# Rescheduling the weight preparation of the layer-0 attention heads (scale, split, square, norm and load steps) inside each unit, with `scale_wv` made a step of its own

A Trainium2 kernel in raw Bass, reviewed for correctness before it was run.

## The reference

~~~python
import numpy as np
import jax
import jax.numpy as jnp
def _softmax(x, axis=-1):
    return jax.nn.softmax(x, axis=axis)
def _gelu(x):
    return jax.nn.gelu(x, approximate=True)
def _silu(x):
    return jax.nn.silu(x)
def _sigmoid(x):
    return jax.nn.sigmoid(x)
def _layernorm(x, axis=-1, eps=1e-05):
    m = jnp.mean(x, axis=axis, keepdims=True)
    v = jnp.var(x, axis=axis, keepdims=True)
    return (x - m) / jnp.sqrt(v + eps)
def _scatter_add(tgt, idx, src, axis=0):
    return tgt.at[idx].add(src)
def _segment_sum(src, seg, n):
    return jax.ops.segment_sum(src, seg, n)
kernel_name = 'mk_sandwich_d2_jaxref_r8_2c8213'
def setup_inputs(seed: int=0):
    np.random.seed(seed)
    _w = jnp.asarray
    def _L0_attn_setup():
        import jax, jax.numpy as jnp
        import numpy as np
        DIM = 256
        HEAD_DIM = 128
        NUM_HEADS = 16
        BATCH = 2
        SEQ = 256
        key = jax.random.key(seed)
        k1, k2, k3 = jax.random.split(key, 3)
        qkv_out = (NUM_HEADS + 2 * NUM_HEADS) * HEAD_DIM
        x = jax.random.normal(k1, (BATCH, SEQ, DIM), dtype=jnp.float32)
        w_qkv = jax.random.normal(k2, (qkv_out, DIM), dtype=jnp.float32) * (1.0 / np.sqrt(DIM))
        w_out = jax.random.normal(k3, (DIM, NUM_HEADS * HEAD_DIM), dtype=jnp.float32) * (1.0 / np.sqrt(NUM_HEADS * HEAD_DIM))
        return {'x': x, 'w_qkv': w_qkv, 'w_out': w_out}
    _L0_attn_in = _L0_attn_setup()
    def _L0_ffn_setup():
        import jax, jax.numpy as jnp
        import numpy as np
        D_MODEL = 256
        D_EXPERT = 1024
        EPS = 1e-08
        def ternary_quant(w):
            scale = jnp.mean(jnp.abs(w)) + EPS
            q = jnp.clip(jnp.round(w / scale), -1.0, 1.0) * scale
            return w + jax.lax.stop_gradient(q - w)
        key = jax.random.key(seed)
        k_x, k_up, k_gate, k_down = jax.random.split(key, 4)
        std_in = 1.0 / np.sqrt(D_MODEL)
        std_exp = 1.0 / np.sqrt(D_EXPERT)
        return {'x': jax.random.normal(k_x, (4, 256, D_MODEL), dtype=jnp.float32), 'W_up': jax.random.normal(k_up, (D_EXPERT, D_MODEL), dtype=jnp.float32) * std_in, 'W_gate': jax.random.normal(k_gate, (D_EXPERT, D_MODEL), dtype=jnp.float32) * std_in, 'W_down': jax.random.normal(k_down, (D_MODEL, D_EXPERT), dtype=jnp.float32) * std_exp}
    _L0_ffn_in = _L0_ffn_setup()
    def _L1_attn_setup():
        import jax, jax.numpy as jnp
        import numpy as np
        N_HEAD = 16
        W_SCALE = 0.02
        def _mla_forward(x, Wdq, Wuq, Wdkv, Wuk, Wuv, Wo):
            B, T, C = x.shape
            nh = N_HEAD
            hs = C // nh
            Lkv = Wdkv.shape[0]
            k_eff = (Wdq.T @ Wuq.T @ Wuk).reshape(nh, hs, Lkv)
            v_eff = (Wuv.T @ Wo.T).reshape(Lkv, nh, hs).transpose(1, 0, 2)
            c_kv = x @ Wdkv.T
            q = (x @ Wdq.T @ Wuq.T).reshape(B, T, nh, hs).transpose(0, 2, 1, 3)
            q_lat = jnp.einsum('bhtd,hdl->bhtl', q, k_eff)
            scores = jnp.einsum('bhtl,bsl->bhts', q_lat, c_kv) / jnp.sqrt(jnp.float32(hs))
            causal = jnp.tril(jnp.ones((T, T), dtype=bool))
            scores = jnp.where(causal[None, None, :, :], scores, jnp.finfo(scores.dtype).min)
            attn = jax.nn.softmax(scores, axis=-1)
            ctx = jnp.einsum('bhts,bsl->bhtl', attn, c_kv)
            y = jnp.einsum('bhtl,hld->bhtd', ctx, v_eff)
            y = y.transpose(0, 2, 1, 3).reshape(B, T, C)
            return (y, c_kv)
        def _reference_tuple_inner(x, Wdq, Wuq, Wdkv, Wuk, Wuv, Wo):
            y, updated_kv_cache = _mla_forward(x, Wdq, Wuq, Wdkv, Wuk, Wuv, Wo)
            return (y, updated_kv_cache)
        key = jax.random.key(seed)
        ks = jax.random.split(key, 7)
        B, T, C, Lq, Lkv = (2, 256, 256, 64, 64)
        x = jax.random.normal(ks[0], (B, T, C), dtype=jnp.float32)
        Wdq = jax.random.normal(ks[1], (Lq, C), dtype=jnp.float32) * W_SCALE
        Wuq = jax.random.normal(ks[2], (C, Lq), dtype=jnp.float32) * W_SCALE
        Wdkv = jax.random.normal(ks[3], (Lkv, C), dtype=jnp.float32) * W_SCALE
        Wuk = jax.random.normal(ks[4], (C, Lkv), dtype=jnp.float32) * W_SCALE
        Wuv = jax.random.normal(ks[5], (C, Lkv), dtype=jnp.float32) * W_SCALE
        Wo = jax.random.normal(ks[6], (C, C), dtype=jnp.float32) * W_SCALE
        return {'x': x, 'Wdq': Wdq, 'Wuq': Wuq, 'Wdkv': Wdkv, 'Wuk': Wuk, 'Wuv': Wuv, 'Wo': Wo}
    _L1_attn_in = _L1_attn_setup()
    def _L1_ffn_setup():
        import jax, jax.numpy as jnp
        import numpy as np
        HIDDEN = 256
        INTER = 688
        LUT_SIZE = 16
        def _ghost_linear(x, idx, lut):
            w = lut[idx]
            return jnp.einsum('bsh,oh->bso', x, w)
        key = jax.random.key(seed)
        k_x, k_lut, k_g, k_u, k_d = jax.random.split(key, 5)
        x = jax.random.normal(k_x, (2, 512, HIDDEN), dtype=jnp.float32)
        lut = jax.random.normal(k_lut, (LUT_SIZE,), dtype=jnp.float32) * 0.02
        gate_idx = jax.random.randint(k_g, (INTER, HIDDEN), 0, LUT_SIZE, dtype=jnp.int32)
        up_idx = jax.random.randint(k_u, (INTER, HIDDEN), 0, LUT_SIZE, dtype=jnp.int32)
        down_idx = jax.random.randint(k_d, (HIDDEN, INTER), 0, LUT_SIZE, dtype=jnp.int32)
        return {'x': x, 'lut': lut, 'gate_idx': gate_idx, 'up_idx': up_idx, 'down_idx': down_idx}
    _L1_ffn_in = _L1_ffn_setup()
    _d = {'L0_attn_x': _L0_attn_in['x'], 'L0_attn_w_qkv': _L0_attn_in['w_qkv'], 'L0_attn_w_out': _L0_attn_in['w_out'], 'L0_ffn_W_up': _L0_ffn_in['W_up'], 'L0_ffn_W_gate': _L0_ffn_in['W_gate'], 'L0_ffn_W_down': _L0_ffn_in['W_down'], 'L1_attn_Wdq': _L1_attn_in['Wdq'], 'L1_attn_Wuq': _L1_attn_in['Wuq'], 'L1_attn_Wdkv': _L1_attn_in['Wdkv'], 'L1_attn_Wuk': _L1_attn_in['Wuk'], 'L1_attn_Wuv': _L1_attn_in['Wuv'], 'L1_attn_Wo': _L1_attn_in['Wo'], 'L1_ffn_lut': _L1_ffn_in['lut'], 'L1_ffn_gate_idx': _L1_ffn_in['gate_idx'], 'L1_ffn_up_idx': _L1_ffn_in['up_idx'], 'L1_ffn_down_idx': _L1_ffn_in['down_idx']}
    _x0 = _d['L0_attn_x']
    _d['L0_attn_x'] = jax.random.normal(jax.random.fold_in(jax.random.key(seed), 1), (1, 1024, 256), dtype=_x0.dtype)
    del _x0
    return _d
def reference(L0_attn_x, L0_attn_w_qkv, L0_attn_w_out, L0_ffn_W_up, L0_ffn_W_gate, L0_ffn_W_down, L1_attn_Wdq, L1_attn_Wuq, L1_attn_Wdkv, L1_attn_Wuk, L1_attn_Wuv, L1_attn_Wo, L1_ffn_lut, L1_ffn_gate_idx, L1_ffn_up_idx, L1_ffn_down_idx):
    def _L0_attn_ref(x, w_qkv, w_out):
        import jax, jax.numpy as jnp
        import numpy as np
        DIM = 256
        HEAD_DIM = 128
        NUM_HEADS = 16
        BATCH = 2
        SEQ = 256
        B, S, _ = x.shape
        H, D = (NUM_HEADS, HEAD_DIM)
        qkv = (x @ w_qkv.T).reshape(B, S, 3 * H, D)
        q = qkv[:, :, :H]
        k = qkv[:, :, H:2 * H]
        v = qkv[:, :, 2 * H:]
        scale = 1.0 / jnp.sqrt(jnp.asarray(D, dtype=x.dtype))
        logits = jnp.einsum('bqhd,bkhd->bhqk', q, k) * scale
        weights = jax.nn.softmax(logits.astype(jnp.float32), axis=-1).astype(logits.dtype)
        combined = jnp.einsum('bhqk,bkhd->bqhd', weights, v).reshape(B, S, H * D)
        return combined @ w_out.T
    def _L0_ffn_ref(x, W_up, W_gate, W_down):
        import jax, jax.numpy as jnp
        import numpy as np
        D_MODEL = 256
        D_EXPERT = 1024
        EPS = 1e-08
        def ternary_quant(w):
            scale = jnp.mean(jnp.abs(w)) + EPS
            q = jnp.clip(jnp.round(w / scale), -1.0, 1.0) * scale
            return w + jax.lax.stop_gradient(q - w)
        wu = ternary_quant(W_up)
        wg = ternary_quant(W_gate)
        wd = ternary_quant(W_down)
        up = jnp.einsum('bsd,ed->bse', x, wu)
        gate = jnp.einsum('bsd,ed->bse', x, wg)
        hidden = jax.nn.silu(up) * gate
        return jnp.einsum('bse,de->bsd', hidden, wd)
    def _L1_attn_ref(x, Wdq, Wuq, Wdkv, Wuk, Wuv, Wo):
        import jax, jax.numpy as jnp
        import numpy as np
        N_HEAD = 16
        W_SCALE = 0.02
        def _mla_forward(x, Wdq, Wuq, Wdkv, Wuk, Wuv, Wo):
            B, T, C = x.shape
            nh = N_HEAD
            hs = C // nh
            Lkv = Wdkv.shape[0]
            k_eff = (Wdq.T @ Wuq.T @ Wuk).reshape(nh, hs, Lkv)
            v_eff = (Wuv.T @ Wo.T).reshape(Lkv, nh, hs).transpose(1, 0, 2)
            c_kv = x @ Wdkv.T
            q = (x @ Wdq.T @ Wuq.T).reshape(B, T, nh, hs).transpose(0, 2, 1, 3)
            q_lat = jnp.einsum('bhtd,hdl->bhtl', q, k_eff)
            scores = jnp.einsum('bhtl,bsl->bhts', q_lat, c_kv) / jnp.sqrt(jnp.float32(hs))
            causal = jnp.tril(jnp.ones((T, T), dtype=bool))
            scores = jnp.where(causal[None, None, :, :], scores, jnp.finfo(scores.dtype).min)
            attn = jax.nn.softmax(scores, axis=-1)
            ctx = jnp.einsum('bhts,bsl->bhtl', attn, c_kv)
            y = jnp.einsum('bhtl,hld->bhtd', ctx, v_eff)
            y = y.transpose(0, 2, 1, 3).reshape(B, T, C)
            return (y, c_kv)
        def _reference_tuple_inner(x, Wdq, Wuq, Wdkv, Wuk, Wuv, Wo):
            y, updated_kv_cache = _mla_forward(x, Wdq, Wuq, Wdkv, Wuk, Wuv, Wo)
            return (y, updated_kv_cache)
        return _reference_tuple_inner(x, Wdq, Wuq, Wdkv, Wuk, Wuv, Wo)[0]
    def _L1_ffn_ref(x, lut, gate_idx, up_idx, down_idx):
        import jax, jax.numpy as jnp
        import numpy as np
        HIDDEN = 256
        INTER = 688
        LUT_SIZE = 16
        def _ghost_linear(x, idx, lut):
            w = lut[idx]
            return jnp.einsum('bsh,oh->bso', x, w)
        gate = _ghost_linear(x, gate_idx, lut)
        up = _ghost_linear(x, up_idx, lut)
        h = jax.nn.silu(gate) * up
        return _ghost_linear(h, down_idx, lut)
    x = L0_attn_x
    x = x + _layernorm(_L0_attn_ref(_layernorm(x, axis=-1), L0_attn_w_qkv, L0_attn_w_out), axis=-1)
    x = x + _layernorm(_L0_ffn_ref(_layernorm(x, axis=-1), L0_ffn_W_up, L0_ffn_W_gate, L0_ffn_W_down), axis=-1)
    x = x + _layernorm(_L1_attn_ref(_layernorm(x, axis=-1), L1_attn_Wdq, L1_attn_Wuq, L1_attn_Wdkv, L1_attn_Wuk, L1_attn_Wuv, L1_attn_Wo), axis=-1)
    x = x + _layernorm(_L1_ffn_ref(_layernorm(x, axis=-1), L1_ffn_lut, L1_ffn_gate_idx, L1_ffn_up_idx, L1_ffn_down_idx), axis=-1)
    return x
_drawn_inputs = setup_inputs
def setup_inputs(seed=0):
    import zlib
    import numpy as np
    out = dict(_drawn_inputs(seed))
    spreads = {}
    factors = {'L1_attn_Wdq': 8.0, 'L1_attn_Wuq': 8.0, 'L1_attn_Wuk': 8.0}
    for name, (base, spread) in spreads.items():
        noise = np.random.default_rng([zlib.crc32(name.encode()), seed]).standard_normal(out[name].shape)
        drawn = base * np.exp(spread * noise) if base else spread * noise
        out[name] = jnp.asarray(drawn.astype(out[name].dtype))
    for name, factor in factors.items():
        out[name] = (out[name] * factor).astype(out[name].dtype)
    return out
~~~

## The kernel before

This version passed the check below.

Parts that the change does not touch are left out, as marked.

~~~python
from contextlib import ExitStack
import concourse.bass as bass
from concourse import mybir
F32 = mybir.dt.float32
F32R = mybir.dt.float32r
I32 = mybir.dt.int32
BF16 = mybir.dt.bfloat16
F16 = mybir.dt.float16
ALU = mybir.AluOpType
ACT = mybir.ActivationFunctionType
AX = mybir.AxisListType
P = 128
NT = 8
D = 256
H0 = 16
NU = 2 * H0
NE = 1024
NI = 688
NIP = 768
LN_EPS = 1e-5
Q_EPS = 1e-8
SCALE0 = 128.0 ** -0.5
NEG = -(2.0 ** 100)
E_UP = 2.0 ** 15
NE_RING = 3
# ... lines 26 to 38 left out
class Waits:
    def __init__(self, engine):
        self.engine, self.passed = engine, {}
    def wait_ge(self, sem, value):
        if self.passed.get(sem.name, 0) < value:
            self.passed[sem.name] = value
            self.engine.wait_ge(sem, value)
# ... lines 46 to 51 left out
def unit(u):
    if u >= NU - 4:
        return H0 - 2 + u % 2, u % 4 // 2
    return u // 2, u % 2
def cuts(w):
# ... lines 57 to 59 left out
def merge(a, b):
# ... lines 61 to 63 left out
    while a or b:
        if a and (not b or done_a * sb <= done_b * sa):
            done_a += a[0][0]
            todo.append(a.pop(0))
        else:
            done_b += b[0][0]
            todo.append(b.pop(0))
    return todo
def steps_of(todo):
    return [f for c, f in todo]
SEQ3 = [(k, 0) for k in range(4)] + [(k, 1) for k in range(8)]
def order_of_heads():
    tables = 7
    width = [("lut", t, v) for t in range(3) for v in range(16)]
    prep = []
    for m in range(3):
        prep += [("tern_load", m), width[0]]
        prep += width[1:6]
        prep += [("abs_sum", m, c) for c in range(4)]
        prep += width[6:10]
        prep.append(("threshold", m))
        prep += width[10:11]
        prep += [("ternary", m, c) for c in range(4)]
        del width[0:11]
    prep += width
    prep += [("lut", t, v) for t in range(3, tables) for v in range(16)]
    def project(what, *at):
        return [(what, *at), (what + "_hi", *at), (what + "_lo", *at)]
    todo = [("stats", 0, 1, 0, 4), ("stats", 0, 1, 4, 4), ("split_wqk", 0)]
    todo += [("norm_in", 0, t) for t in range(4)] + [("turn_in", 0, 0)]
    todo += [("norm_in", 0, t) for t in range(4, 8)] + [("turn_in", 0, 1)]
    todo += [("load_wqk", 1), ("square_wv", 0)]
    for which, half in ((1, 0), (0, 0), (1, 1), (0, 1)):
        todo += project("qk", 0, which, half)
    todo += [("norm_wv", 0), ("split_wqk", 1), ("load_wqk", 2), ("turn_norm", 0), ("split_wv", 0), ("load_wv", 2),
             ("split_wo", 0), ("load_wo", 1)]
    for j in range(4):
        todo += [("scores", 0, j), ("max", 0, j), ("exp", 0, j)]
        if j > 0:
            todo += [("cast_e", 0, j - 1), ("rest_e", 0, j - 1)]
        todo += project("v", 0, j)
    todo += [("split_wqk", 2), ("square_wv", 2), ("norm_wv", 2)]
    loads = [("load_wqk", 3)]
    order = ("S0 A3 A4 X0 M0 h3 l3 i0 e0 x0 h0 y0 S1 A5 A6 X1 M1 e1 l0 x1 h1 y1 "
             "S2 A7 X2 M2 f0 F0 e2 l1 x2 h2 y2 S3 A0 A1 A2 M3 e3 l2 O0 O1 o0 o1").split()
    last = "A3 A4 h3 l3 i0 A5 A6 A7 f0 F0 O0 o0 O1 o1 A0 A1 A2".split()
    end = "A3 A4 A5 A6 A7 f0 F0 O0 o0 O1 o1".split()
    slots = ["y0", "y1", "y2", "l2", "o0"]
    out0 = [("norm_out", 1, t) for t in range(4)]
    in0 = [("norm_in", 1, t) for t in range(4)]
    beside = {
        (NU - 1, "A3"): [("stats", 1, 0, 0, 4)],
        (NU - 1, "A5"): [("tern_wide", 2)],
        (NU - 1, "A6"): out0[0:2],
        (NU - 1, "A7"): out0[2:4],
        (NU - 1, "F0"): [("stats", 1, 1, 0, 4), ("tern_wide", 0)],
        (NU - 1, "o0"): in0[0:2],
        (NU - 1, "O1"): [("tern_wide", 1)],
        (NU - 1, "A0"): in0[2:4],
        (NU - 1, "A2"): [("silu_table", 0), ("turn_in", 1, 0)],
        (NU, "F0"): [("up_gate", 0, 0, 0)],
        (NU, "o1"): [("up_gate", 0, 1, 0)],
    }
    y, z = H0 - 2, H0 - 1
    ends = {NU - 5: [("qk", z, 0, 0), ("qk", z, 1, 0), ("qk", z, 1, 1)],
            NU - 4: [("v", y, 2), ("v", y, 3), ("qk", y, 0, 1)],
            NU - 3: [("qk", z, 0, 1)], NU - 2: [], NU - 1: [], NU: []}
    for u in range(NU + 1):
        h, half = u // 2, u % 2
        h2 = h - h % 2
        proj = ([("qk", h2 + 1, 0, 0), ("qk", h2 + 1, 1, 0), ("qk", h2 + 1, 1, 1)],
                [("qk", h2 + 1, 0, 1), ("qk", h2 + 2, 1, 0), ("qk", h2 + 2, 1, 1)],
                [("qk", h2 + 2, 0, 0), ("v", h2 + 2, 0), ("v", h2 + 2, 1)],
                [("qk", h2 + 2, 0, 1), ("v", h2 + 2, 2), ("v", h2 + 2, 3)])[u % 4]
        proj = ends.get(u, proj)
        for step in (order if u < NU - 1 else last if u < NU else end):
            what, j = step[0], int(step[1])
            if what in "SMe":
                todo.append(({"S": "scores", "M": "max", "e": "exp"}[what], u + 1, j))
            elif what in "hl":
                todo.append(({"h": "cast_e", "l": "rest_e"}[what], u if j == 3 else u + 1, j))
            elif what == "i":
                todo.append(("row_inv", u))
            elif what == "A" and j < 3:
                todo.append(("attend", u, j))
            elif what == "A" and u > 0:
                todo.append(("attend", u - 1, j))
            elif what in "fF" and u > 0:
                todo.append(({"f": "finish_hi", "F": "finish_lo"}[what], u - 1))
            elif what in "Oo" and u > 0:
                todo.append(({"O": "out_proj", "o": "out_scale"}[what], u - 1, j))
            elif what in "Xxy" and j < len(proj):
                todo.append(project(*proj[j])["Xxy".index(what)])
            if step == "l1":
                todo += loads
                loads = []
            if step in slots and u > 0 and prep:
                left = len(slots) * (NU - 1 - u) - slots.index(step)
                n = -(-len(prep) // max(1, left))
                todo += prep[:n]
                del prep[:n]
            todo += beside.get((u, step), [])
        if u % 4 == 1 and h2 + 3 < H0:
            todo.append(("split_wqk", h2 + 3))
            loads += [("load_wqk", n) for n in (h2 + 4,) if n < H0]
        if u % 4 == 3 and h2 + 4 < H0:
            todo.append(("split_wqk", h2 + 4))
            loads.append(("load_wqk", h2 + 5))
        if u % 4 == 2 and h2 + 4 < H0:
            todo.append(("square_wv", h2 + 4))
        if u % 4 == 3 and h2 + 4 < H0:
            todo.append(("norm_wv", h2 + 4))
        if u % 4 == 0 and h2 + 2 < H0:
            todo += [("turn_norm", h2 + 2), ("split_wv", h2 + 2)]
            loads += [("load_wv", n) for n in (h2 + 4,) if n < H0]
        if half == 0 and h + 1 < H0:
            todo.append(("split_wo", h + 1))
            loads += [("load_wo", n) for n in (h + 2,) if n < H0]
    return todo + [("reuse", "heads")]
def hidden_steps(f, steps):
    todo, unsplit, early = [], [], {(0, 0, 0), (0, 1, 0), (1, 0, 0), (1, 1, 0)}
    second = False
    for step in steps:
        if step[0] == "hidden":
            e, half = step[1:]
            if (f, e, half) not in early:
                todo.append(("up_gate", f, e, half))
            todo.append(("hidden", f, e, half))
            unsplit.append((e, half))
            if half == 0 or second:
                while len(unsplit) > 1:
                    todo.append(("split_hidden", f, *unsplit.pop(0)))
        elif step[0] == "split":
            while unsplit:
                todo.append(("split_hidden", f, *unsplit.pop(0)))
        else:
            todo.append(step)
            second = second or step == ("down", f, 1)
    return todo
def order_of_ffn0():
    b1, b2 = 1, 2
    todo = [("stats", b1, 0, 4, 4), ("values_zero",), ("maxima_zero",), ("hidden", 0, 0), ("hidden", 1, 0)]
    todo += [("norm_out", b1, t) for t in range(4, 8)]
    todo += [("hidden", 2, 0), ("stats", b1, 1, 4, 4), ("hidden", 3, 0), ("split_q",), ("hidden", 4, 0)]
    todo += [("norm_in", b1, t) for t in range(4, 8)]
    todo += [("fold_b",), ("split_dw",), ("hidden", 5, 0), ("hidden", 6, 0), ("fold_k", 0), ("hidden", 7, 0),
             ("fold_k", 1), ("keys_zero", 3), ("split",), ("fold_v",), ("turn_in", b1, 1),
             ("down", 0, 0), ("down", 0, 1), ("hidden", 0, 1), ("stats", b2, 0, 0, 4), ("hidden", 1, 1)]
    todo += [("norm_out", b2, t) for t in range(4)]
    todo += [("hidden", 2, 1), ("stats", b2, 1, 0, 4), ("hidden", 3, 1), ("hidden", 4, 1), ("hidden", 5, 1)]
    todo += [("norm_in", b2, t) for t in range(4)]
    todo += [("hidden", 6, 1), ("turn_in", b2, 0), ("hidden", 7, 1), ("keys_zero", 0), ("keys_zero", 1),
             ("split",), ("point", "ffn0"), ("reuse", "ffn0")]
    return hidden_steps(0, todo)
def norms(what, b, t0, n):
    return [(what, b, t) for t in range(t0, t0 + n)]
def order_of_latent():
# ... lines 221 to 225 left out
    def shifts(p):
        return [(0.6, ("shift", p, half)) for half in range(2)]
    def ahead(g):
        if g == 3:
            return ([(0.5, ("split_gu", m)) for m in range(4)] + [(0.2, ("split_dn", e)) for e in range(6)])
# ... lines 231 to 237 left out
    def behind(g):
        todo = []
        for k in range(10):
            if k < 8:
                todo += [(0.2 + 0.1 * (8 - k), ("weights", 4 * g + j, k)) for j in (0, 1)]
            if k == 1 and g > 0:
                todo.append((0.1, ("heads_out", g - 1, 1)))
            if k == 6:
                todo.append((0.1, ("heads_out", g, 0)))
            if k == 1:
                todo[4 - (g > 0):4 - (g > 0)] = shifts(2 * g + 1)
            if k == 7 and g < 2:
                todo += proj(2 * g + 4)
            if 1 <= k <= 8:
                todo += [(0.2 + 0.1 * (9 - k), ("weights", 4 * g + j, k - 1)) for j in (2, 3)]
            if k >= 2:
                todo.append((0.03, ("combine", g, k - 2)))
        return todo
    beside3 = {(6, 2): [("heads_out", 3, 0)], (7, 0): [("stats", 3, 0, 0, 4)],
               (8, 0): norms("norm_out", 3, 0, 4), (9, 0): [("stats", 3, 1, 0, 4)],
               (10, 0): norms("norm_in", 3, 0, 4), (11, 0): [("turn_in", 3, 0)]}
    def beside(i, place):
        return [(0.1 if n == 0 else 0.0, s) for n, s in enumerate(beside3.get((i, place), []))]
    def last_group():
        todo = []
        for i in range(14):
            if i < 12:
                todo += [(cost3(i), ("weights3", 12 + j, *SEQ3[i])) for j in (0, 1)]
            if i == 1:
                todo.append((0.1, ("heads_out", 2, 1)))
                todo[3:3] = shifts(7)
            todo += beside(i, 0)
# ... lines 270 to 272 left out
            if i >= 2:
                todo.append((0.1, ("combine3", *SEQ3[i - 2])))
            todo += beside(i, 2)
        return todo
# ... lines 277 to 293 left out
    todo += steps_of(merge(first[:4], merge(maxima(1)[8:], proj(2))))
    todo += steps_of(merge(first[4:], ahead(0)))
    for g in range(1, 4):
        todo += steps_of(merge(behind(g) if g < 3 else last_group(), ahead(g)))
    todo += [("silu_table", 1), ("up_gate", 1, 0, 0), ("heads_out", 3, 1), ("up_gate", 1, 1, 0), ("point", "ffn1"),
             ("stats", 3, 0, 4, 2), ("stats", 3, 0, 6, 2), ("reuse", "ffn1")]
    return todo
def order_of_ffn1():
    todo = [("hidden", 0, 0)] + norms("norm_out", 3, 4, 4) + [("hidden", 1, 0), ("stats", 3, 1, 4, 2),
            ("stats", 3, 1, 6, 2), ("hidden", 2, 0), ("hidden", 3, 0)] + norms("norm_in", 3, 4, 4)
    todo += [("hidden", 4, 0), ("turn_in", 3, 1), ("hidden", 5, 0), ("split",), ("hidden", 0, 1), ("hidden", 1, 1),
             ("down", 1, 0), ("down", 1, 1), ("hidden", 2, 1), ("stats", 4, 0, 0, 4), ("hidden", 3, 1),
             ("hidden", 4, 1)] + norms("norm_out", 4, 0, 4)
    todo += [("hidden", 5, 1), ("split",), ("down", 1, 2), ("stats", 4, 0, 4, 2)] + norms("norm_out", 4, 4, 2)
    todo += [("down", 1, 3), ("stats", 4, 0, 6, 2)] + norms("norm_out", 4, 6, 2)
    return hidden_steps(1, todo)
def build(nc, a, out):
    with ExitStack() as top:
        ended = {}
        def signal(name, by, step=1):
            return Signal(top.enter_context(nc.semaphore(name)), ended, by, step)
        def landing(name):
            return signal(name, "DMA", 16)
        def sbuf(ctx, name, shape, dt=F32):
            return ctx.enter_context(nc.sbuf_tensor(name, shape, dt))
        ps = top.enter_context(nc.psum_tensor("ps", [P, 8, 512], F32))
        X = sbuf(top, "X", [P, NT, D])
        XN = sbuf(top, "XN", [P, NT, D])
        XH = sbuf(top, "XH", [P, 2, 1024], F32R)
        XL = sbuf(top, "XL", [P, 2, 1024], F32R)
        ident = sbuf(top, "ident", [P, P])
        QH, QL, KH, KL = (sbuf(top, n, [P, 2, 1024], F32R) for n in ("QH", "QL", "KH", "KL"))
# ... lines 326 to 338 left out
        with ExitStack() as ctx:
            VH, VL = (sbuf(ctx, n, [P, 2, NT, 256], F16) for n in ("VH", "VL"))
# ... lines 341 to 350 left out
            E = sbuf(ctx, "E", [P, NE_RING, 1024])
            EP = sbuf(ctx, "EP", [P, NE_RING, 2, 1024], F16)
            ET16 = sbuf(ctx, "ET16", [P, 2, 16, 512], F16)
            OH, OL = (sbuf(ctx, n, [P, 512], F32R) for n in ("OH", "OL"))
# ... lines 355 to 357 left out
            OT = sbuf(ctx, "OT", [P, 3, 256])
            prw = sbuf(ctx, "prw", [P, NI])
            ptm = sbuf(ctx, "ptm", [P, 2, NI])
        QW = [sbuf(top, f"QW{i}", [P, 1024], F32R) for i in range(2)]
        KW = [sbuf(top, f"KW{i}", [P, 1024], F32R) for i in range(2)]
        VW = [sbuf(top, f"VW{i}", [P, 512], F32R) for i in range(2)]
        DW = [[sbuf(top, f"DW{m}{i}", [P, 2, P], F32R) for i in range(2)] for m in range(2)]
        pat = sbuf(top, "pat", [P, 16])
        CS = [sbuf(top, f"CS{m}", [P, 1024], F32R) for m in range(2)]
        VX = sbuf(top, "VX", [P, NT, 512])
        NM = sbuf(top, "NM", [P, 2, NT, P])
# ... lines 369 to 371 left out
        with ExitStack() as ctx:
# ... lines 373 to 377 left out
            B2 = sbuf(ctx, "B2", [64, P])
            ffn0_tiles = ffn_tiles(ctx, "f0", 8)
        with ExitStack() as ctx:
            Q2B = sbuf(ctx, "Q2", [P, 2, 1024], F32R)
            R1 = sbuf(ctx, "R1", [P, 3, 512], F32R)
            rr = sbuf(ctx, "rr", [P, 2, 16])
            M1 = sbuf(ctx, "M1", [P, 32])
            ET = sbuf(ctx, "ET", [P, 10, 1024])
        with ExitStack() as ctx:
# ... lines 387 to 389 left out
        YS = tern[:, 1, :].bitcast(F32)
        R2 = tern[:, 2, :].bitcast(F32).rearrange("p (a n) -> p a n", a=2)
        TU = [t[:, :, :].rearrange("p a n -> p (a n)") for t in (QH, QL, KH)]
        raw = wgu[:, :, :].rearrange("p a n -> p (a n)")
        vx4 = VX[:, :, :].rearrange("p t (h c) -> p t h c", h=16)
        KT = [QH, QL, KH, KL]
        Q2 = [XL[:, 0, :], XL[:, 1, :], Q2B[:, 0, :], Q2B[:, 1, :]]
        OB = ps[:, 7, :]
        YB = ps[:, 6:8, :].rearrange("p a n -> p (a n)")
        SI, HF, HH, HL = zip(ffn0_tiles, ffn1_tiles)
        SCALES = [(tsc[:, 0:1], tsc[:, 1:2], tsc[:, 2:3]), (1.0, 1.0, 1.0)]
        NTILE = [8, 6]
        GU = [QW[0], QW[1], KW[0], KW[1]]
        GL = [KT[m // 2][:, m % 2, :] for m in range(4)]
        DN = [CS[e // 4][:, e % 4 * D:e % 4 * D + D] for e in range(6)]
        DL = [VW[e // 2][:, e % 2 * D:e % 2 * D + D] for e in range(4)]
# ... lines 406 to 411 left out
        TABLES = [(wdn[:, 2 * c:2 * c + 2, :].rearrange("p a n -> p (a n)"),
# ... lines 413 to 433 left out
        e_turned = [landing(f"e_turned{i}") for i in range(NE_RING)]
        ones_in, v_squared, v_scaled = (signal(n, "POOL") for n in ("ones_in", "v_squared", "v_scaled"))
        v_normed, norm_turned = signal("v_normed", "PE"), signal("norm_turned", "PE")
        v_norm, v_power, v_factor, v_unit = (signal(n, "DVE") for n in ("v_norm", "v_power", "v_factor", "v_unit"))
# ... lines 438 to 464 left out
        def added(t):
            return o_added[H0 - 1, t]
        def ln_ready(b, o, t):
            if o == 1:
# ... lines 469 to 474 left out
        BANK = {}
        POINT = {}
        POOL_DONE = {}
        free_work, free_scores, free_ring = [None] * 3, [None] * 2, [None] * 6
        free_pair, free_single = {}, {}
        count = {"work": 0, "scores": 0, "ring": 0, "pair": 0, "single": 0, "r1": 0, "r2": 0}
        def take(step, kind, n):
            i = count[kind] % n
            count[kind] += 1
            return i
        def take_work(step, release):
# ... lines 486 to 517 left out
            elif what == "norm_in":
                in_normed.mark(*at)
            else:
                return False
            return True
        half_set.mark(0)
        ones_in.mark(0)
        for t in range(2):
            index_in[t].mark(t)
        lut_started = 1
        for x in x_in:
            x.mark(0)
        ident_in.mark(0)
        lut_in.mark(0)
        wqk_in.mark(0)
        wv_in.mark(0)
        wo_in.mark(0)
        OT_OF, o_n = {}, 0
        free_sum = [None, None]
        SUMS = {}
        for step in HEADS:
            what, at = step[0], step[1:]
            if mark_norms(*step):
                continue
            if what == "turn_in":
                for k in range(2):
                    for x in (x_turned, x_hi, x_lo):
                        x.mark(at[0], k, at[1])
            elif what in ("split_wqk", "split_wv", "split_wo"):
                kind, h = what.replace("split_w", ""), at[0]
                if kind == "v":
                    v_scaled.mark(h)
                w_hi.mark(kind, h)
                w_lo.mark(kind, h)
            elif what == "load_wqk":
                wqk_in.mark(*at)
            elif what == "load_wv":
                wv_in.mark(*at)
            elif what == "load_wo":
                wo_in.mark(*at)
            elif what in ("qk", "v"):
                projected.mark(*step)
            elif what in ("qk_hi", "v_hi"):
                qkv_hi.mark(what[:-3], *at)
            elif what in ("qk_lo", "v_lo"):
                qkv_lo.mark(what[:-3], *at)
            elif what == "scores":
                scored.mark(*at)
            elif what == "max":
                maxed.mark(*at)
            elif what == "exp":
                exped.mark(*at)
            elif what == "row_inv":
                inverted.mark(*at)
            elif what == "cast_e":
                e_hi.mark(*at)
            elif what == "rest_e":
                e_lo.mark(*at)
                e_turned[(4 * at[0] + at[1]) % NE_RING].mark(*at)
            elif what == "square_wv":
                v_squared.mark(*at)
            elif what == "norm_wv":
                v_normed.mark(*at)
                v_norm.mark(*at)
                v_power.mark(*at)
                v_factor.mark(*at)
            elif what == "turn_norm":
                norm_turned.mark(*at)
                v_unit.mark(*at)
            elif what == "attend":
                attended.mark(*at)
            elif what == "finish_hi":
                o_hi.mark(*at)
            elif what == "finish_lo":
                o_lo.mark(*at)
            elif what == "out_proj":
                o_projected.mark(*unit(at[0]), at[1])
            elif what == "out_scale":
                u, g = at
                h, half = unit(u)
                for i in range(2):
                    t = 4 * half + 2 * g + i
                    o_scaled.mark(h, t)
                    if h > 0:
                        OT_OF[h, t] = (o_n % 3, OT_OF.get(("user", o_n - 3)))
                        OT_OF["user", o_n] = o_added.mark(h, t)
                        o_n += 1
            elif what == "tern_load":
                raw_in.mark(*at)
            elif what == "abs_sum":
                SUMS[step] = free_sum[0]
                free_sum[0] = abs_summed.mark(*at)
# ... lines 610 to 618 left out
            elif what == "lut":
                t, v = at
                if v == 0 and 1 <= t < 6:
                    index_in[(t + 1) % 2].mark(t + 1)
                picked.mark(t, v)
# ... lines 624 to 633 left out
        for step in HEADS:
# ... lines 635 to 640 left out
            elif what == "scores":
                i = take(step, "scores", 2)
                BANK[step] = (i, free_scores[i])
                free_scores[i] = exped[at]
            elif what == "norm_wv":
                take_work(step, v_norm[at])
            elif what == "turn_norm":
                take_work(step, v_unit[at])
            elif what == "out_proj":
# ... lines 650 to 658 left out
        TERN_WIDE = [tern_wide(m) for m in (2, 0, 1)]
# ... lines 660 to 732 left out
        for step in LATENT:
# ... lines 734 to 777 left out
            elif what == "shift":
                m_turned.mark(*at)
                take_ring(step, q_shifted.mark(*at))
            elif what == "weights":
                h, k = at
                j = h % 4
# ... lines 784 to 876 left out
        def _(e):
# ... lines 878 to 884 left out
            for what, *at in HEADS:
                if what == "load_wqk":
                    h, = at
                    w.wait_ge(*w_lo["qk", h - 1])
                    e.dma_start(wqr[:, :, :], a["wqk"][:, h, :, :]).then_inc(wqk_in.sem, 16)
                elif what == "load_wv":
                    h, = at
                    w.wait_ge(*w_lo["v", h - 2])
                    e.dma_start(wvr[:, :, :], a["wv"][:, h // 2, :, :]).then_inc(wv_in.sem, 16)
                elif what == "load_wo":
                    h, = at
                    w.wait_ge(*w_lo["o", h - 1])
# ... lines 897 to 911 left out
            e.dma_start(pat[:, :], a["pat"]).then_inc(pat_in.sem, 16)
            loads = ((wu[:, :, :], "l1_wuq"), (wk[:, :, :], "l1_wuk2"), (wq_r, "l1_wdq_rep"), (wu_r, "l1_wuq_rep"),
                     (wv[:, :, :], "l1_wuv2"), (wo_p[:, :, :], "l1_wot"), (dq[0][:, :, :], "l1_wdq2"),
                     (dq[1][:, :, :], "l1_wdkv2"))
            for i, (dst, name) in enumerate(loads):
                e.dma_start(dst, a[name]).then_inc(l1_in[i].sem, 16)
            e.dma_start(mask, a["mask"]).then_inc(mask_in.sem, 16)
# ... lines 919 to 924 left out
        def _(e):
# ... lines 926 to 950 left out
            def down(f, j):
# ... lines 952 to 954 left out
                for i in range(2):
                    ts = slice((2 * j + i) % 4 * P, (2 * j + i) % 4 * P + P)
                    for n in range(NTILE[f]):
                        pairs = down_products(f, n, ts)
                        for q, (l, m, need) in enumerate(pairs):
                            w.wait_ge(*need)
                            w.wait_ge(*h_lo[f, n, j // 2])
                            mm = e.matmul(bank[:, i * 256:i * 256 + 256], l, m, start=n == 0 and q == 0,
                                          stop=n == NTILE[f] - 1 and q == len(pairs) - 1)
                mm.then_inc(downed.sem, 1)
            for step in HEADS:
# ... lines 966 to 992 left out
                elif what == "scores":
# ... lines 994 to 1004 left out
                    mm.then_inc(scored.sem, 1)
                elif what == "norm_wv":
                    h, = at
                    i, freed = BANK[step]
# ... lines 1009 to 1013 left out
                    mm.then_inc(v_normed.sem, 1)
                elif what == "turn_norm":
                    h, = at
                    i, freed = BANK[step]
# ... lines 1018 to 1022 left out
                elif what == "attend":
# ... lines 1024 to 1028 left out
                    w.wait_ge(*qkv_lo["v", h - h % 2, k // 2])
                    if k == 0 and u > 0:
                        w.wait_ge(*o_lo[u - 1])
                    mm = three(OB, VH[:, b, k, vs_], VL[:, b, k, vs_], ET16[:, u % 2, k, :], ET16[:, u % 2, 8 + k, :],
# ... lines 1033 to 1218 left out
        def _(e):
# ... lines 1220 to 1255 left out
            for step in HEADS:
# ... lines 1257 to 1269 left out
                elif what == "split_wv":
                    h, = at
                    w.wait_ge(*v_scaled[h])
                    if h >= 2:
                        w.wait_ge(*projected["v", h - 2, 3])
# ... lines 1275 to 1374 left out
            for step in LATENT:
# ... lines 1376 to 1400 left out
                elif what == "project":
# ... lines 1402 to 1409 left out
                    if which == 1:
                        r2, freed = R2_OF[step]
                        w.each([freed])
                        e.activation(R2[:, r2, :], bank, ACT.Identity, scale=pat[:, 5:6]).then_inc(k_lo_in.sem, 1)
                elif what == "weights":
                    h, k = at
                    wide = 1024 - P * k
# ... lines 1417 to 1423 left out
                elif what == "weights3":
# ... lines 1425 to 1431 left out
                    e.activation(ET[:, r // 2, 512 * (r % 2):512 * (r % 2) + wide], ps[:, BANK[step][0], n - wide:n],
                                 ACT.Exp).then_inc(weight_exped.sem, 1)
                elif what in ("combine", "combine3") and step in YS_BUSY:
                    g, k = (at[0], at[1]) if what == "combine" else (3, at[0])
                    half = k // 4
# ... lines 1437 to 1457 left out
        def _(e):
# ... lines 1459 to 1495 left out
            for step in HEADS:
# ... lines 1497 to 1538 left out
                elif what == "rest_e":
# ... lines 1540 to 1542 left out
                    e.scalar_tensor_tensor(out=EP[:, n % NE_RING, 1, :], in0=E[:, n % NE_RING, :], scalar=E_UP,
                                           in1=EP[:, n % NE_RING, 0, :], op0=ALU.mult,
                                           op1=ALU.subtract).then_inc(e_lo.sem, 1)
                elif what == "norm_wv":
                    h, = at
                    w.wait_ge(*v_normed[h])
                    if h >= 2:
                        w.wait_ge(*norm_turned[h - 2])
                        w.wait_ge(*v_scaled[h - 2])
                    e.tensor_scalar(vs[:, :], ps[:, 4 + BANK[step][0], 0:256], 2.0 ** -100, None,
                                    ALU.max).then_inc(v_norm.sem, 1)
# ... lines 1554 to 1557 left out
                    e.tensor_scalar(vs[:, :].bitcast(I32), vp[:, :].bitcast(I32), -1.0, float(201 << 23), ALU.mult,
                                    ALU.add).then_inc(v_factor.sem, 1)
                elif what == "turn_norm":
                    h, = at
                    b = h // 2 % 2
# ... lines 1563 to 1601 left out
                elif what == "lut":
# ... lines 1603 to 1605 left out
                    if v == 0:
                        w.wait_ge(*lut_in[0])
                        if compared.at and t >= 3:
                            w.wait_ge(*compared[2, 3, 1])
                        if t >= 1:
# ... lines 1611 to 1613 left out
                    else:
                        w.each([SUMS[step]])
                        e.tensor_scalar(ptm[:, v % 2, 0:n], index_tile(t), float(v), lut[:, v:v + 1], ALU.is_equal,
                                        ALU.mult).then_inc(picked.sem, 1)
                elif what == "tern_wide" and at[0] > 0:
                    w.wait_ge(*scored[NU - 1, 3])
                    e.tensor_copy(TU[at[0]], tern[:, at[0], :]).then_inc(tern_wide_v.sem, 1)
# ... lines 1621 to 1646 left out
            for step in LATENT:
# ... lines 1648 to 1683 left out
                elif what == "row_max":
# ... lines 1685 to 1690 left out
                    src = ps[:, BANK[step][0], 0:n]
                    half = M1[:, 16 * (p % 2) + 8 * hh + i8:16 * (p % 2) + 8 * hh + i8 + 1]
                    w.wait_ge(*max_scored[h, i8, part])
                    w.wait_ge(*mask_in[0])
# ... lines 1695 to 1752 left out
        def _(e):
# ... lines 1754 to 1763 left out
                e.tensor_tensor(nb[:, o, ts], nm[:, o, ts], rs[:, o, ts], ALU.mult).then_inc(ln_shift.sem, 1)
            def keys_zero(step, i):
                w.wait_ge(*POINT[step])
                if i == 3:
                    w.wait_ge(*fold_lo["fold_k", 1])
                w.wait_ge(*POOL_DONE[step])
                for hh in range(2):
                    rows = slice(64 - 64 * hh, 128 - 64 * hh)
                    if hh == 1:
                        w.wait_ge(*zeroed["keys", i, 0])
                    e.memset(f32(KT[i][rows, hh, :]), 0.0).then_inc(zeroed.sem, 1)
            e.memset(mhalf[:, :], -0.5).then_inc(half_set.sem, 1)
            e.memset(f32(ones[:, :]), 1.0).then_inc(ones_in.sem, 1)
            for t in range(2):
                e.dma_start(index_tile(t), TABLES[t][1]).then_inc(index_in[t].sem, 16)
            for step in HEADS:
                what, at = step[0], step[1:]
                if what == "stats":
                    stats(*at)
                elif what == "split_wqk":
                    h, = at
                    w.wait_ge(*w_hi["qk", h])
                    e.tensor_tensor(wql[:, h % 2, :, :], wqr[:, :, :], f32(wqh[:, h % 2, :, :]),
                                    ALU.subtract).then_inc(w_lo.sem, 1)
                elif what == "square_wv":
                    h, = at
                    w.wait_ge(*wv_in[h])
                    if h >= 2:
                        w.wait_ge(*v_normed[h - 2])
                    e.tensor_tensor(wvs[:, :, :], wvr[:, :, :], wvr[:, :, :], ALU.mult).then_inc(v_squared.sem, 1)
                elif what == "split_wv":
                    h, = at
                    w.wait_ge(*v_factor[h])
                    w.wait_ge(*v_squared[h])
                    factors = vs[:, :].rearrange("p (k n) -> p k n", k=1).broadcast_to([P, 2, 256])
                    e.tensor_tensor(wvr[:, :, :], wvr[:, :, :], factors, ALU.mult).then_inc(v_scaled.sem, 1)
                    w.wait_ge(*w_hi["v", h])
                    e.tensor_tensor(wvl[:, :, :], wvr[:, :, :], f32(wvh[:, :, :]),
                                    ALU.subtract).then_inc(w_lo.sem, 1)
                elif what == "split_wo":
                    h, = at
                    w.wait_ge(*w_hi["o", h])
                    e.tensor_tensor(wol[:, h % 2, :], wor[:, :], f32(woh[:, h % 2, :]),
                                    ALU.subtract).then_inc(w_lo.sem, 1)
                elif what == "out_scale":
                    u, g = at
                    h, half = unit(u)
                    for i in range(2):
                        t = 4 * half + 2 * g + i
                        if h > 0:
                            w.wait_ge(*o_scaled[h, t])
                            if h > 1:
                                w.wait_ge(*o_added[h - 1, t])
                            e.tensor_tensor(XN[:, t, :], XN[:, t, :], OT[:, OT_OF[h, t][0], :],
                                            ALU.add).then_inc(o_added.sem, 1)
                elif what == "ternary":
                    m, c = at
                    w.wait_ge(*compared[m, c, 1])
                    e.tensor_tensor(tern[:, m, c * 512:c * 512 + 512], ptm[:, 1, 0:512], ptm[:, 0, 0:512],
                                    ALU.subtract).then_inc(tern_set.sem, 1)
                elif what == "lut":
                    t, v = at
                    dst, _, n = TABLES[t]
                    if v == 0:
                        if 1 <= t < 6:
                            w.wait_ge(*lut_added[t - 1, 15])
                            e.dma_start(index_tile(t + 1), TABLES[t + 1][1]).then_inc(index_in[(t + 1) % 2].sem, 16)
                    else:
# ... lines 1832 to 1834 left out
                        e.tensor_tensor(dst, dst, ptm[:, v % 2, 0:n], ALU.add).then_inc(lut_added.sem, 1)
                elif what == "tern_wide" and at[0] == 0:
                    w.wait_ge(*scored[NU - 1, 3])
                    e.tensor_copy(TU[0], tern[:, 0, :]).then_inc(tern_wide_g.sem, 1)
# ... lines 1839 to 1866 left out
            for step in LATENT:
# ... lines 1868 to 1872 left out
                elif what == "reuse":
                    w.each(POINT[at[0]].values())
                elif what == "project" and at[0] > 0 and at[1] == 1:
                    p, _, half = at
                    r, r2, cs = R1_OF[step][0], R2_OF[step][0], slice(half * 512, half * 512 + 512)
                    w.wait_ge(*k_lo_in[p, half])
                    w.wait_ge(*POOL_DONE[step])
                    for hh in range(2):
# ... lines 1881 to 1887 left out
                        e.tensor_tensor(KT[p % 4][rows, hh, cs], R2[rows, r2, :], f32(R1[rows, r, :]),
                                        ALU.subtract).then_inc(k_split_g.sem, 1)
                elif what == "weights":
                    h, k = at
                    tile = ET[:, ET_OF[h, k][0], 0:P]
                    w.wait_ge(*weight_exped[h, k, 0])
                    w.wait_ge(*POOL_DONE[step])
                    e.affine_select(out=tile, in_=tile, compare_op=ALU.is_ge, fill=0.0, base=0, pattern=[[1, P]],
                                    channel_multiplier=-1).then_inc(masked.sem, 1)
                elif what == "weights3" and at[1] // 4 == at[2]:
                    r = ET3_OF[at][0]
                    tile = ET[:, r // 2, 512 * (r % 2):512 * (r % 2) + P]
# ... lines 1900 to 1911 left out
def arrange(inp):
    import numpy as np
    c = np.ascontiguousarray
    r = {"x": c(inp["L0_attn_x"])}
    w = np.asarray(inp["L0_attn_w_qkv"]).T.reshape(2, P, 3, H0, P)
    r["wqk"] = c(w[:, :, 0:2].transpose(1, 3, 0, 2, 4).reshape(P, H0, 2, 256))
    r["wv"] = c(w[:, :, 2].reshape(2, P, 8, 256).transpose(1, 2, 0, 3))
    r["wo"] = c(np.asarray(inp["L0_attn_w_out"]).T.reshape(H0, P, D).transpose(1, 0, 2))
    tern = [np.asarray(inp["L0_ffn_W_up"]).T.reshape(2, P, NE).transpose(1, 0, 2).reshape(P, 2048),
            np.asarray(inp["L0_ffn_W_gate"]).T.reshape(2, P, NE).transpose(1, 0, 2).reshape(P, 2048),
# ... lines 1922 to 1966 left out
def kernel(**inputs):
# ... lines 1968 to 1974 left out
    for name, v in laid.items():
        arrays[f"in_{name}"] = v
        aps[name] = nc.dram_tensor(f"in_{name}", v.shape, _mybir.dt.from_np(v.dtype), kind="ExternalInput").ap()
    out = nc.dram_tensor("out_0", (1, 1024, 256), F32, kind="ExternalOutput").ap()
# ... lines 1979 to 1982 left out
~~~

## The change

The change spreads the per-head weight work through each attention unit instead of piling it up at the unit's end. New marks `w0`, `w1`, `w2` in `order`, with a `weights` table keyed by `u % 4`, say where each step goes, and `after` queues the next load for the next `l1` in the list. Scaling the value weights becomes its own step, `scale_wv`, so that GpSimd can finish it well before ScalarE needs the scaled weights for `split_wv`. The table-preparation slots move to marks `p0` to `p4`.

~~~diff
--- before.py
+++ after.py
@@ -94,22 +94,26 @@
     todo += [("norm_in", 0, t) for t in range(4, 8)] + [("turn_in", 0, 1)]
     todo += [("load_wqk", 1), ("square_wv", 0)]
     for which, half in ((1, 0), (0, 0), (1, 1), (0, 1)):
         todo += project("qk", 0, which, half)
-    todo += [("norm_wv", 0), ("split_wqk", 1), ("load_wqk", 2), ("turn_norm", 0), ("split_wv", 0), ("load_wv", 2),
+    todo += [("norm_wv", 0), ("split_wqk", 1), ("load_wqk", 2), ("scale_wv", 0), ("turn_norm", 0), ("split_wv", 0), ("load_wv", 2),
              ("split_wo", 0), ("load_wo", 1)]
     for j in range(4):
         todo += [("scores", 0, j), ("max", 0, j), ("exp", 0, j)]
         if j > 0:
             todo += [("cast_e", 0, j - 1), ("rest_e", 0, j - 1)]
         todo += project("v", 0, j)
     todo += [("split_wqk", 2), ("square_wv", 2), ("norm_wv", 2)]
     loads = [("load_wqk", 3)]
-    order = ("S0 A3 A4 X0 M0 h3 l3 i0 e0 x0 h0 y0 S1 A5 A6 X1 M1 e1 l0 x1 h1 y1 "
-             "S2 A7 X2 M2 f0 F0 e2 l1 x2 h2 y2 S3 A0 A1 A2 M3 e3 l2 O0 O1 o0 o1").split()
+    order = ("S0 A3 A4 X0 w0 M0 h3 l3 i0 e0 x0 h0 y0 p0 S1 A5 A6 X1 M1 e1 l0 w1 x1 h1 y1 p1 "
+             "S2 A7 X2 M2 f0 F0 e2 l1 x2 h2 y2 p2 S3 A0 A1 A2 M3 e3 l2 p3 O0 O1 o0 o1 w2 p4").split()
     last = "A3 A4 h3 l3 i0 A5 A6 A7 f0 F0 O0 o0 O1 o1 A0 A1 A2".split()
+    weights = {(0, "w0"): [("scale_wv", 2)], (0, "w1"): [("split_wo", 1), ("turn_norm", 2)], (0, "w2"): [("split_wv", 2)],
+               (1, "w1"): [("split_wqk", 3)], (2, "w0"): [("square_wv", 4)], (2, "w1"): [("split_wo", 2)],
+               (3, "w0"): [("norm_wv", 4)], (3, "w1"): [("split_wqk", 4)]}
+    after = {"split_wqk": ("load_wqk", 1), "split_wv": ("load_wv", 2), "split_wo": ("load_wo", 1)}
     end = "A3 A4 A5 A6 A7 f0 F0 O0 o0 O1 o1".split()
-    slots = ["y0", "y1", "y2", "l2", "o0"]
+    slots = ["p0", "p1", "p2", "p3", "p4"]
     out0 = [("norm_out", 1, t) for t in range(4)]
     in0 = [("norm_in", 1, t) for t in range(4)]
     beside = {
         (NU - 1, "A3"): [("stats", 1, 0, 0, 4)],
@@ -156,30 +160,19 @@
                 todo.append(project(*proj[j])["Xxy".index(what)])
             if step == "l1":
                 todo += loads
                 loads = []
+            for kind, ahead in weights.get((u % 4, step), []):
+                if h2 + ahead < H0:
+                    todo.append((kind, h2 + ahead))
+                    if kind in after and h2 + ahead + after[kind][1] < H0:
+                        loads.append((after[kind][0], h2 + ahead + after[kind][1]))
             if step in slots and u > 0 and prep:
                 left = len(slots) * (NU - 1 - u) - slots.index(step)
                 n = -(-len(prep) // max(1, left))
                 todo += prep[:n]
                 del prep[:n]
             todo += beside.get((u, step), [])
-        if u % 4 == 1 and h2 + 3 < H0:
-            todo.append(("split_wqk", h2 + 3))
-            loads += [("load_wqk", n) for n in (h2 + 4,) if n < H0]
-        if u % 4 == 3 and h2 + 4 < H0:
-            todo.append(("split_wqk", h2 + 4))
-            loads.append(("load_wqk", h2 + 5))
-        if u % 4 == 2 and h2 + 4 < H0:
-            todo.append(("square_wv", h2 + 4))
-        if u % 4 == 3 and h2 + 4 < H0:
-            todo.append(("norm_wv", h2 + 4))
-        if u % 4 == 0 and h2 + 2 < H0:
-            todo += [("turn_norm", h2 + 2), ("split_wv", h2 + 2)]
-            loads += [("load_wv", n) for n in (h2 + 4,) if n < H0]
-        if half == 0 and h + 1 < H0:
-            todo.append(("split_wo", h + 1))
-            loads += [("load_wo", n) for n in (h + 2,) if n < H0]
     return todo + [("reuse", "heads")]
 def hidden_steps(f, steps):
     todo, unsplit, early = [], [], {(0, 0, 0), (0, 1, 0), (1, 0, 0), (1, 1, 0)}
     second = False
@@ -544,10 +537,8 @@
                     for x in (x_turned, x_hi, x_lo):
                         x.mark(at[0], k, at[1])
             elif what in ("split_wqk", "split_wv", "split_wo"):
                 kind, h = what.replace("split_w", ""), at[0]
-                if kind == "v":
-                    v_scaled.mark(h)
                 w_hi.mark(kind, h)
                 w_lo.mark(kind, h)
             elif what == "load_wqk":
                 wqk_in.mark(*at)
@@ -575,8 +566,10 @@
                 e_lo.mark(*at)
                 e_turned[(4 * at[0] + at[1]) % NE_RING].mark(*at)
             elif what == "square_wv":
                 v_squared.mark(*at)
+            elif what == "scale_wv":
+                v_scaled.mark(*at)
             elif what == "norm_wv":
                 v_normed.mark(*at)
                 v_norm.mark(*at)
                 v_power.mark(*at)
@@ -1790,14 +1783,16 @@
                     w.wait_ge(*wv_in[h])
                     if h >= 2:
                         w.wait_ge(*v_normed[h - 2])
                     e.tensor_tensor(wvs[:, :, :], wvr[:, :, :], wvr[:, :, :], ALU.mult).then_inc(v_squared.sem, 1)
-                elif what == "split_wv":
+                elif what == "scale_wv":
                     h, = at
                     w.wait_ge(*v_factor[h])
                     w.wait_ge(*v_squared[h])
                     factors = vs[:, :].rearrange("p (k n) -> p k n", k=1).broadcast_to([P, 2, 256])
                     e.tensor_tensor(wvr[:, :, :], wvr[:, :, :], factors, ALU.mult).then_inc(v_scaled.sem, 1)
+                elif what == "split_wv":
+                    h, = at
                     w.wait_ge(*w_hi["v", h])
                     e.tensor_tensor(wvl[:, :, :], wvr[:, :, :], f32(wvh[:, :, :]),
                                     ALU.subtract).then_inc(w_lo.sem, 1)
                 elif what == "split_wo":
~~~

## The check

The check is the build for the chip, then a run in the instruction-level simulator with its race detector on. The run must end, and the outputs must be finite and agree with the reference within bounds. The ways it can end:

A. it passes
B. a data race: two accesses to the same memory (SBUF, PSUM or DRAM) that nothing orders, a PSUM bank conflict among them
C. a semaphore race: a wait that different increments can meet, or an increment or clear that is not ordered with a wait and can change what the wait sees
D. deadlock or hang: instructions wait on each other for ever, whether the build finds the cycle, the simulator stops, or the run times out
E. NaN or inf turns up in an output or on the way
F. wrong values: finite, but they differ from the reference by more than the check allows
G. a read of memory that was never written or still holds another tile's data, or an access out of bounds
H. the build refuses the kernel: no space, an operand or instruction that the hardware rules do not allow, or a check of the builder such as low-precision accumulation
I. the chip stops the program with an error

## The review, before the run

The engines run in order over one list, `HEADS`. Moving a step is safe only if everything it waits for still stands earlier in the list, or can run without this engine's later steps. Each moved step is checked against the last use of the buffer it overwrites.

**split_wo (least trust).** The buffers have two slots: `wol[:, h % 2, :]` and `woh[:, h % 2, :]`. So `split_wo(h)` overwrites the weights of head h-2.
- `order` emits `("out_proj", u - 1, j)` at `O0 O1`, near the end of unit u.
- Head 0 has units 0 and 1. Its last projection, `out_proj(1, 1)`, stands at `O1` of u=2.
- The old code appended `split_wo(h + 1)` after the whole step loop, so `split_wo(2)` came after `O1` of u=2.
- The new entry `(2, "w1"): [("split_wo", 2)]` puts `split_wo(2)` after `l0` of u=2, before `A7`, `f0 F0`, `A0` and `O0 O1`.
- The conflict recurs for every later head, through `(0, "w1")` and `(2, "w1")` alike.

The slot-0 write now precedes its last reader in the list. GpSimd waits only for `w_hi["o", h]`, so any guard is ScalarE's wait before it writes `woh`. That line is not shown. The sibling branch waits for `projected["v", h - 2, 3]`, so the natural guard is `o_projected[h - 2, 1, 1]`.

With that guard the u=2 trace is:
- ScalarE stops at `w1` until PE finishes `out_proj(1, 1)`. Its own `x1`, `e2` and probably `f0` lie behind that point.
- PE must pass `A0` first, which has `w.wait_ge(*o_lo[u - 1])`, that is `o_lo[1]` from `F0` of u=2.
- `F0` reads PSUM, so by the PSUM page of the Trainium skill GpSimd cannot run it. It falls to VectorE, behind `y1` and `M2`.
- `y1` needs the high part from `x1`. `F0` needs the high part from `f0`. The high parts are most likely ScalarE's, as the weights' are.
- If `out_proj` takes work banks, X0, X1, X2, O0, O1 cycle over three banks. `O1` then reuses X1's bank, which `y1` frees.

So ScalarE waits for PE, PE for VectorE, and VectorE for ScalarE. GpSimd also stops at `w_hi["o", 2]`. If there were no explicit guard, because the old place after `o1` implied the order, the same move would be a data race on `woh`. A pass would need both high parts to be made off ScalarE.

**turn_norm.** It moves from the end of u%4==0 to `w1`, before `f0 F0` of that unit. `b = h // 2 % 2` suggests two slots of per-partition units. If `finish` reads them, `turn_norm(4)` at u=4 overwrites the slot of heads 0 and 1 before unit 3 is finished. This is the same kind of inversion, but it comes later than u=2.

**Checked and sound.**
- `split_wqk(h2+3)` at u%4==1 `w1`: the last use, `qk(h2+1, 0, 1)`, is X0 of that unit, earlier.
- `split_wqk(h2+4)` at u%4==3 `w1`: the last use, `qk(h2+2, 0, 1)`, is X0, earlier. Head 15 is split at u=25, before its projections at u=27.
- `scale_wv(h2+2)` at u%4==0 `w0`: `norm_wv` stands a unit earlier, and the step waits for `v_factor` and `v_squared`.
- `vs`: VectorE still waits for `norm_turned[h - 2]` and `v_scaled[h - 2]`, both earlier in the list.
- `split_wv` at `w2`: `v_scaled` and the previous pair's last v projection are earlier.
- `square_wv(h2+4)`: its load is flushed at `l1` of u%4==1, a unit before.
- Counts: `v_scaled.mark(*at)` moves with its single increment. `w_hi` and `w_lo` keep one mark and one increment per split, in list order.
- `loads`: `w1` precedes `l1`, and each load waits for the `w_lo` that frees its landing tile.
- `prep`: at u=30, `p4` gives `left = 1`, so the list empties as before. The letters `w` and `p` match no other branch.
- Shapes, dtypes and arithmetic are unchanged.

Chances: A 6%, B 11%, C 1%, D 77%, E 1%, F 2%, G 1%, H 1%, I 0%.

Forecast: D

## The result

The version deadlocked.

~~~text
DeadlockException: Deadlock detected!
simulate(): machine quiescent with 46 timeline(s) still parked — deadlock:
  core 0 I-103: parked on SemWait { wait: SyncWait { sync_type: semaphore, id: 159, ant_name: Some("e_lo"), wait_mode: sem_ge_imm, wait_value: Some(14), wait_reg: None }, receive_overhead_ns: 0 }
  core 0 I-10603: parked on SemWait { wait: SyncWait { sync_type: semaphore, id: 134, ant_name: Some("w_hi"), wait_mode: sem_ge_imm, wait_value: Some(9), wait_reg: None }, receive_overhead_ns: 35 }
  core 0 I-10605: parked on DeviceAcquire { device: Engine { engine: Pool, component: WAIT_STAGE }, role: OTHER, parts: DeviceParts { mask: 65535, mode: 0 } }
  core 0 I-5923: parked on SemWait { wait: SyncWait { sync_type: semaphore, id: 139, ant_name: Some("o_projected"), wait_mode: sem_ge_imm, wait_value: Some(4), wait_reg: None }, receive_overhead_ns: 8 }
  core 0 I-5925: parked on DeviceAcquire { device: Engine { engine: Activation, component: WAIT_STAGE }, role: OTHER, parts: DeviceParts { mask: 65535, mode: 0 } }
  core 0 I-5927: parked on DeviceAcquire { device: Engine { engine: Activation, component: WAIT_STAGE }, role: OTHER, parts: DeviceParts { mask: 65535, mode: 0 } }
  core 0 I-8286: parked on SemWait { wait: SyncWait { sync_type: semaphore, id: 152, ant_name: Some("qkv_hi"), wait_mode: sem_ge_imm, wait_value: Some(16), wait_reg: None }, receive_overhead_ns: 7 }
  core 0 I-8288: parked on DeviceAcquire { device: Engine { engine: DVE, component: WAIT_STAGE }, role: OTHER, parts: DeviceParts { mask: 65535, mode: 0 } }
  core 0 I-8290: parked on DeviceAcquire { device: Engine { engine: DVE, component: WAIT_STAGE }, role: OTHER, parts: DeviceParts { mask: 65535, mode: 0 } }
  core 0 I-8292: parked on DeviceAcquire { device: Engine { engine: DVE, component: WAIT_STAGE }, role: OTHER, parts: DeviceParts { mask: 65535, mode: 0 } }
  core 0 I-833: parked on DeviceAcquire { device: Engine { engine: PE, component: WAIT_STAGE }, role: OTHER, parts: DeviceParts { mask: 65535, mode: 0 } }
  core 0 I-833: parked on SemWait { wait: SyncWait { sync_type: semaphore, id: 160, ant_name: Some("o_lo"), wait_mode: sem_ge_imm, wait_value: Some(2), wait_reg: None }, receive_overhead_ns: 29 }
  core 0 I-834: parked on DeviceAcquire { device: Engine { engine: PE, component: WAIT_STAGE }, role: OTHER, parts: DeviceParts { mask: 65535, mode: 0 } }
  core 0 I-835: parked on DeviceAcquire { device: Engine { engine: PE, component: WAIT_STAGE }, role: OTHER, parts: DeviceParts { mask: 65535, mode: 0 } }
[cut]
~~~

## The repair

A later version passed the same check. Against the failing version:

~~~diff
--- before.py
+++ after.py
@@ -101,20 +101,20 @@
         todo += [("scores", 0, j), ("max", 0, j), ("exp", 0, j)]
         if j > 0:
             todo += [("cast_e", 0, j - 1), ("rest_e", 0, j - 1)]
         todo += project("v", 0, j)
     todo += [("split_wqk", 2), ("square_wv", 2), ("norm_wv", 2)]
     loads = [("load_wqk", 3)]
     order = ("S0 A3 A4 X0 w0 M0 h3 l3 i0 e0 x0 h0 y0 p0 S1 A5 A6 X1 M1 e1 l0 w1 x1 h1 y1 p1 "
              "S2 A7 X2 M2 f0 F0 e2 l1 x2 h2 y2 p2 S3 A0 A1 A2 M3 e3 l2 p3 O0 O1 o0 o1 w2 p4").split()
     last = "A3 A4 h3 l3 i0 A5 A6 A7 f0 F0 O0 o0 O1 o1 A0 A1 A2".split()
-    weights = {(0, "w0"): [("scale_wv", 2)], (0, "w1"): [("split_wo", 1), ("turn_norm", 2)], (0, "w2"): [("split_wv", 2)],
-               (1, "w1"): [("split_wqk", 3)], (2, "w0"): [("square_wv", 4)], (2, "w1"): [("split_wo", 2)],
+    weights = {(0, "w0"): [("scale_wv", 2)], (0, "w2"): [("turn_norm", 2), ("split_wv", 2), ("split_wo", 1)],
+               (1, "w1"): [("split_wqk", 3)], (2, "w0"): [("square_wv", 4)], (2, "w2"): [("split_wo", 2)],
                (3, "w0"): [("norm_wv", 4)], (3, "w1"): [("split_wqk", 4)]}
     after = {"split_wqk": ("load_wqk", 1), "split_wv": ("load_wv", 2), "split_wo": ("load_wo", 1)}
     end = "A3 A4 A5 A6 A7 f0 F0 O0 o0 O1 o1".split()
     slots = ["p0", "p1", "p2", "p3", "p4"]
     out0 = [("norm_out", 1, t) for t in range(4)]
     in0 = [("norm_in", 1, t) for t in range(4)]
     beside = {
         (NU - 1, "A3"): [("stats", 1, 0, 0, 4)],
         (NU - 1, "A5"): [("tern_wide", 2)],
~~~

## Why

**The fault.** The cause is the new `weights` entry `(2, "w1"): [("split_wo", 2)]`. The entry `("split_wo", 1)` under `(0, "w1")` has the same fault for later heads. `split_wo(h)` refills slot `h % 2` of the split output weights, so it must wait for the last projection of head h-2. The change puts it before that projection in the list that every engine follows.

**Code order in unit u=2.** `w1` stands after `l0`. After it come `x1 h1 y1 p1 S2 A7 X2 M2 f0 F0`, then `S3 A0`, and only near the end `O0 O1`. The last reader of head 0's weights is `out_proj(1, 1)`, which `order` emits at `O1` of u=2. The refill is at `w1`, so the waiter stands before the work it waits for.

**The values in the message, counted from the lists.**
- `o_projected` 4: `out_proj` of unit 0 gives 1 and 2 in u=1. Unit 1 gives 3 and 4 in u=2, so 4 is `O1` of u=2. The waiter, I-5923, is followed by I-5925 and I-5927, parked on Activation.
- `w_hi` 9: the prelude has five splits (qk 0, qk 1, v 0, o 0, qk 2). Unit 0 adds `split_wo(1)` and `split_wv(2)`, and u=1 adds `split_wqk(3)`. The ninth is `split_wo(2)`. GpSimd waits for ScalarE's half of it.
- `qkv_hi` 16: eight in the prelude, three each in u=0 and u=1, then `x0` and `x1` of u=2. The sixteenth is `x1`, which stands just after `w1`. VectorE waits for it, at `y1`.
- `o_lo` 2: `F0` of u=2, which finishes unit 1. PE (I-833) waits for it at `A0`, by `w.wait_ge(*o_lo[u - 1])`.
- `e_lo` 14: three in the prelude, four each in u=0 and u=1, then `l3 l0 l1` of u=2. The fourteenth is `l1`, which stands after `y1`. I-103 is a victim behind the cycle.

**The cycle.** ScalarE is at `w1` and waits for PE's `O1`. PE is at `A0`, before `O1`, and waits for `F0`. VectorE is at `y1`, before `F0`, and waits for `x1`. ScalarE's `x1` stands behind `w1`. If `finish_lo` were on ScalarE instead, `F0` would still be behind `w1`, so the loop closes either way. With `finish_lo` on either of these engines, GpSimd is not needed for the cycle.

**The repair.** It moves `("split_wo", 2)` to `(2, "w2")` and `("split_wo", 1)` to `(0, "w2")`. `w2` stands after `O0 O1 o0 o1`, so every projection that the wait names is now earlier in the list. This cures the order; the guard stays and nothing is silenced. Both moves matter. The first removes this hang. The second removes the same inversion at u=4, where `split_wo(3)` would stand before `out_proj(3, 1)` (not run).

The repair also moves `("turn_norm", 2)` from `w1` to `w2`. This has no part in the message: at u=0 it had already passed. At u=4, if `b = h // 2 % 2` picks a slot, `turn_norm(4)` would have reused slot 0 before unit 3 was finished. Whether that would fail is not settled, since its readers and waits are left out. The separate `scale_wv` step, the `p` marks and the `after` table stay in the passing version and are not at fault.

**Not settled.** ScalarE's wait line in `split_wo` and the engine of `finish_lo` are left out. The wait is inferred from `o_projected` 4 together with `w_hi` 9 still pending.

## On a chip

It would hang on a chip too, because each engine takes these steps in program order (TensorE may pull a weight load ahead, but not a matmul) and none of the three waits in the cycle can ever be met. This rests on the code order and on the Trainium skill, "Debugging Trainium Hangs", which lists unsatisfiable semaphore waits as a cause of hangs; no chip run is shown.

## The review in hindsight

The forecast was right, and the deciding step was comparing the new place of the refill with its last reader: "The slot-0 write now precedes its last reader in the list." It then took the missing guard from the sibling `split_wv` branch, "the natural guard is `o_projected[h - 2, 1, 1]`", which by count is the value 4 in the message.

The trace that followed names the same stops as the tool: ScalarE at `w1`, PE at `A0` on `o_lo[1]`, VectorE at `y1`, and GpSimd at `w_hi["o", 2]`. Its further argument about three work banks was not needed, since PE stopped at `A0` before reaching `O1`. The `turn_norm` suspicion was marked as coming later than u=2, and the run ended before it could be tested. There is no real flaw to name.

## What to carry to other kernels

When steps move in a list that several in-order engines share, find for each moved write the last reader of the slot it reuses, and check that the reader still stands earlier in the list. A place at the end of a loop body can carry an ordering that no line states. A correct guard does not make an early place safe: it turns the inversion into a cycle as soon as the reader depends on work queued behind the guard. Counting the awaited semaphore values back to list steps shows which step each engine is waiting for, and helps to place the step at which it stopped.
